# First version of a hand-synchronised two-layer LoRA-mixture kernel with folded weights and split float32r products

A Trainium2 kernel in raw Bass, reviewed for correctness before it was run.

## The reference

~~~python
import numpy as np
import jax
import jax.numpy as jnp
def _softmax(x, axis=-1):
    return jax.nn.softmax(x, axis=axis)
def _gelu(x):
    return jax.nn.gelu(x, approximate=True)
def _silu(x):
    return jax.nn.silu(x)
def _sigmoid(x):
    return jax.nn.sigmoid(x)
def _layernorm(x, axis=-1, eps=1e-05):
    m = jnp.mean(x, axis=axis, keepdims=True)
    v = jnp.var(x, axis=axis, keepdims=True)
    return (x - m) / jnp.sqrt(v + eps)
def _scatter_add(tgt, idx, src, axis=0):
    return tgt.at[idx].add(src)
def _segment_sum(src, seg, n):
    return jax.ops.segment_sum(src, seg, n)
kernel_name = 'mk_adaln_ffn_d1_seqx_r4_418668'
def setup_inputs(seed: int=0):
    np.random.seed(seed)
    _w = jnp.asarray
    def _rec_inputs():
        import jax
        import jax.numpy as jnp
        _rk = jax.random.key(seed)
        x = -0.000125 + 0.9999 * jax.random.normal(jax.random.fold_in(_rk, 1), (32, 64, 1024), jnp.float32)
        _lenS = 64 - jax.random.randint(jax.random.fold_in(_rk, 7), (32,), 0, max(1, 64 // 4) + 1, jnp.int32)
        _lenS2 = 64 - jax.random.randint(jax.random.fold_in(_rk, 8), (32,), 0, max(1, 64 // 4) + 1, jnp.int32)
        itok_B_0_7 = jax.random.randint(jax.random.fold_in(_rk, 11), (32,), 0, 8, jnp.int32)
        return (x, itok_B_0_7)
    x, itok_B_0_7 = _rec_inputs()
    def _L0_cond_setup():
        import jax, jax.numpy as jnp
        import numpy as np
        TOP_K = 2
        LANG_BIAS = 5.0
        SCALING = 32.0 / 16.0
        LANGUAGE_PAD_ID = -1
        key = jax.random.key(seed)
        ks = jax.random.split(key, 6)
        B, T, D, O, E, R = (4, 512, 1024, 1024, 8, 16)
        x = jax.random.normal(ks[0], (B, T, D), dtype=jnp.float32)
        language_ids = jax.random.randint(ks[1], (B,), 0, E).astype(jnp.int64)
        W = jax.random.normal(ks[2], (O, D), dtype=jnp.float32) * (1.0 / np.sqrt(D))
        Wr = jax.random.normal(ks[3], (E, D), dtype=jnp.float32) * (1.0 / np.sqrt(D))
        A = jax.random.normal(ks[4], (E, R, D), dtype=jnp.float32) * (1.0 / np.sqrt(D))
        Bm = jax.random.normal(ks[5], (O, R), dtype=jnp.float32) * 0.0
        Bm = jnp.broadcast_to(Bm, (E, O, R)) + jax.random.normal(ks[5], (E, O, R), dtype=jnp.float32) * 0.02
        return {'x': x, 'language_ids': language_ids, 'W': W, 'Wr': Wr, 'A': A, 'B': Bm}
    _L0_cond_all = _L0_cond_setup()
    _L0_cond_in = {k: v for k, v in _L0_cond_all.items() if k in ('W', 'Wr', 'A', 'B')}
    del _L0_cond_all
    def _L0_ffn_setup():
        import jax, jax.numpy as jnp
        import numpy as np
        SCALE = 16.0 / 8.0
        key = jax.random.key(seed)
        ks = jax.random.split(key, 6)
        B, S, IN, OUT, E, R = (4, 512, 1024, 1024, 4, 8)
        x = jax.random.normal(ks[0], (B, S, IN), dtype=jnp.float32)
        W = jax.random.normal(ks[1], (OUT, IN), dtype=jnp.float32) * 0.02
        b = jax.random.normal(ks[2], (OUT,), dtype=jnp.float32) * 0.02
        A = jax.random.normal(ks[3], (E, R, IN), dtype=jnp.float32) * 0.02
        Bm = jax.random.normal(ks[4], (E, OUT, R), dtype=jnp.float32) * 0.02
        Wr = jax.random.normal(ks[5], (E, IN), dtype=jnp.float32) * 0.02
        return {'x': x, 'W': W, 'b': b, 'A': A, 'Bm': Bm, 'Wr': Wr}
    _L0_ffn_all = _L0_ffn_setup()
    _L0_ffn_in = {k: v for k, v in _L0_ffn_all.items() if k in ('W', 'b', 'A', 'Bm', 'Wr')}
    del _L0_ffn_all
    return {'x': x, 'itok_B_0_7': itok_B_0_7, 'L0_cond_W': _L0_cond_in['W'], 'L0_cond_Wr': _L0_cond_in['Wr'], 'L0_cond_A': _L0_cond_in['A'], 'L0_cond_B': _L0_cond_in['B'], 'L0_ffn_W': _L0_ffn_in['W'], 'L0_ffn_b': _L0_ffn_in['b'], 'L0_ffn_A': _L0_ffn_in['A'], 'L0_ffn_Bm': _L0_ffn_in['Bm'], 'L0_ffn_Wr': _L0_ffn_in['Wr']}
def reference(x, itok_B_0_7, L0_cond_W, L0_cond_Wr, L0_cond_A, L0_cond_B, L0_ffn_W, L0_ffn_b, L0_ffn_A, L0_ffn_Bm, L0_ffn_Wr):
    import jax
    import jax.numpy as jnp
    def _L0_cond_ref(x, language_ids, W, Wr, A, B):
        import jax, jax.numpy as jnp
        import numpy as np
        TOP_K = 2
        LANG_BIAS = 5.0
        SCALING = 32.0 / 16.0
        LANGUAGE_PAD_ID = -1
        base = jnp.einsum('btd,od->bto', x, W)
        E = Wr.shape[0]
        logits = jnp.einsum('btd,ed->bte', x.astype(jnp.float32), Wr.astype(jnp.float32))
        expert_targets = language_ids
        valid = expert_targets >= 0
        tgt = jnp.where(valid, expert_targets, 0)
        bias = jax.nn.one_hot(tgt, E, dtype=logits.dtype) * LANG_BIAS
        bias = jnp.where(valid[:, None], bias, 0.0)
        logits = logits + bias[:, None, :]
        topw, topi = jax.lax.top_k(logits, TOP_K)
        weights = jax.nn.softmax(topw, axis=-1)
        gates = jnp.sum(jax.nn.one_hot(topi, E, dtype=weights.dtype) * weights[..., None], axis=-2)
        gates = gates.astype(x.dtype)
        h = jnp.einsum('btd,erd->bter', x, A)
        lora_out = jnp.einsum('bter,bte,eor->bto', h, gates, B)
        return base + SCALING * lora_out
    def _L0_ffn_ref(x, W, b, A, Bm, Wr):
        import jax, jax.numpy as jnp
        import numpy as np
        SCALE = 16.0 / 8.0
        base_out = jnp.einsum('bsi,oi->bso', x, W) + b
        gates = jax.nn.softmax(jnp.einsum('bsi,ei->bse', x, Wr), axis=-1)
        proj_r = jnp.einsum('bsi,eri->bser', x, A)
        lora_out = jnp.einsum('bser,eor->bseo', proj_r, Bm)
        lora_mix = jnp.einsum('bse,bseo->bso', gates * SCALE, lora_out)
        return base_out + lora_mix
    x = x + _L0_ffn_ref(_L0_cond_ref(x, itok_B_0_7, L0_cond_W, L0_cond_Wr, L0_cond_A, L0_cond_B), L0_ffn_W, L0_ffn_b, L0_ffn_A, L0_ffn_Bm, L0_ffn_Wr)
    return x
_drawn_inputs = setup_inputs
def setup_inputs(seed=0):
    import zlib
    import numpy as np
    out = dict(_drawn_inputs(seed))
    spreads = {}
    factors = {'L0_cond_Wr': 6.978, 'L0_ffn_b': 3.315, 'L0_ffn_Wr': 3.433}
    for name, (base, spread) in spreads.items():
        noise = np.random.default_rng([zlib.crc32(name.encode()), seed]).standard_normal(out[name].shape)
        drawn = base * np.exp(spread * noise) if base else spread * noise
        out[name] = jnp.asarray(drawn.astype(out[name].dtype))
    for name, factor in factors.items():
        out[name] = (out[name] * factor).astype(out[name].dtype)
    return out
~~~

## The kernel

A first version; none has passed the check yet.

The kernel multiplies the two dense layers together once on chip, so that each 128-token tile needs a single contraction against a folded matrix; the residual enters as an added identity. Every float32 operand is split into a float32r high part and low part, and three products recover close to float32 precision. ScalarE makes the high parts, except that of `v`, and VectorE the low parts, while TensorE contracts tile t+1 with the two small LoRA steps of tile t woven between its K chunks. All five engines are ordered by explicit semaphores, and token loads, PSUM pairs and output rows are double-buffered by tile parity.

~~~python
import concourse.bass as bass
from concourse import mybir
from contextlib import ExitStack
def adaln_ffn_kernel(nc, head, fold_tail, tokens, gate_proj, mix_rows, language, out):
    F32 = mybir.dt.float32
    F32R = mybir.dt.float32r
    I32 = mybir.dt.int32
    U32 = mybir.dt.uint32
    ALU = mybir.AluOpType
    ACT = mybir.ActivationFunctionType
    AX = mybir.AxisListType
    P = 128
    D = out.shape[1]
    KC = D // P
    TILES = out.shape[0] // P
    HALF = 512
    E1 = 8
    ER1 = gate_proj.shape[2] - E1
    R1 = ER1 // E1
    MCOLS = head.shape[2] - 3 * P
    SMALL2 = MCOLS - D
    E2 = 4
    ER2 = SMALL2 - E2
    R2 = ER2 // E2
    SMALL = SMALL2 + ER1 + E1
    COLS = D + SMALL
    MIX = mix_rows.shape[0]
    LANG_BIAS = 5.0
    HEAD_W = MCOLS + 3 * P
    HEAD_TILES = 3
    PAIRED = KC + 1 - HEAD_TILES
    PROJ_AT, LOGIT_AT = SMALL2, SMALL2 + ER1
    GATE_LOAD, MIX_LOAD, PAIR_LOAD = KC, KC + 1, KC + 2
    ctx = ExitStack()
    with ctx:
        def sb(name, shape, dt=F32):
            return ctx.enter_context(nc.sbuf_tensor(name, shape, dt))
        def sem(name):
            return ctx.enter_context(nc.semaphore(name))
        c_high = sb("c_high", [P, 1 + KC, COLS], F32R)
        c_low = sb("c_low", [P, 1 + KC, COLS], F32R)
        st_high = sb("st_high", [P, 4, KC, P], F32R)
        st_low = sb("st_low", [P, 4, KC, P], F32R)
        stage = sb("stage", [P, 2, HEAD_W])
        mix = sb("mix", [MIX, D], F32R)
        mix_is_low = sb("mix_is_low", [P, 1])
        mix_sign = sb("mix_sign", [P, 1])
        ident = sb("ident", [P, P])
        ident_r = sb("ident_r", [P, P], F32R)
        lang_i = sb("lang_i", [P, TILES], I32)
        lang_f = sb("lang_f", [P, TILES])
        expert_no = sb("expert_no", [P, E1])
        lang_bias = sb("lang_bias", [P, TILES, E1])
        logits = sb("logits", [P, E1])
        top = sb("top", [P, E1])
        top_at = sb("top_at", [P, E1], U32)
        top_at_f = sb("top_at_f", [P, 2])
        pair_exp = sb("pair_exp", [P, 1])
        pair_half = sb("pair_half", [P, 1])
        pair_scale = sb("pair_scale", [P, 1])
        gate_second = sb("gate_second", [P, E1])
        gates = sb("gates", [P, E1])
        u = sb("u", [P, ER1])
        ut_high = sb("ut_high", [P, P], F32R)
        ut_low = sb("ut_low", [P, P], F32R)
        neg_max = sb("neg_max", [P, 1])
        y_exp = sb("y_exp", [P, E2])
        y_sum = sb("y_sum", [P, 1])
        y_half = sb("y_half", [P, 1])
        y_scale = sb("y_scale", [P, 1])
        v = sb("v", [P, ER2])
        v_rows = sb("v_rows", [P, MIX])
        vt = sb("vt", [MIX, P], F32R)
        with nc.sbuf_tensor("m_high", [P, KC, MCOLS], F32R) as m_high, \
                nc.sbuf_tensor("m_low", [P, KC, MCOLS], F32R) as m_low:
            pass
        rows = sb("rows", [P, 2, D])
        wide = ctx.enter_context(nc.psum_tensor("wide", [P, 3, D], F32))
        narrow = ctx.enter_context(nc.psum_tensor("narrow", [P, 2, HALF], F32))
        ut_psum = wide[:, 2, 0:P]
        vt_psum = wide[0:MIX, 2, HALF:HALF + P]
        staged = [sem("staged_0"), sem("staged_1")]
        lang_here = sem("lang_here")
        ident_zero = sem("ident_zero")
        ident_made = sem("ident_made")
        ident_rounded = sem("ident_rounded")
        mask_zero = sem("mask_zero")
        mask_made = sem("mask_made")
        mask_sign = sem("mask_sign")
        expert_made = sem("expert_made")
        high_made = sem("high_made")
        low_made = sem("low_made")
        mix_tmp = sem("mix_tmp")
        contracted = sem("contracted")
        fold_high = sem("fold_high")
        banks_free = [sem("banks_free_0"), sem("banks_free_1"), sem("banks_free_2")]
        folded = sem("folded")
        vec = sem("vec")
        carried = sem("carried")
        top_ready = sem("top_ready")
        pair_exp_ready = sem("pair_exp_ready")
        u_ready = sem("u_ready")
        u_turned = sem("u_turned")
        ut_high_ready = sem("ut_high_ready")
        ut_low_ready = sem("ut_low_ready")
        y_small_ready = sem("y_small_ready")
        neg_max_ready = sem("neg_max_ready")
        y_exp_ready = sem("y_exp_ready")
        v_high_ready = sem("v_high_ready")
        v_ready = sem("v_ready")
        v_turned = sem("v_turned")
        vt_ready = sem("vt_ready")
        z_ready = sem("z_ready")
        left_ready = sem("left_ready")
        right_ready = sem("right_ready")
        rows_free = [sem("rows_free_0"), sem("rows_free_1")]
        def high_bits(t):
            return t.bitcast(F32)
        block = ctx.enter_context(nc.Block())
        SLOT = (3, 0)
        NARROW = (1, 0)
        JT = PAIRED // 2
        @block.sync
        def _(sp):
            def stage_is_free(n):
                sp.wait_ge(low_made, n - 1)
            def into_stage(par, src, width, rows_=P):
                sp.dma_start(stage[0:rows_, par, 0:width], src).then_inc(staged[par], 16)
            for k in range(KC):
                if k >= 2:
                    stage_is_free(k)
                into_stage(k % 2, head[k], HEAD_W)
            stage_is_free(GATE_LOAD)
            into_stage(GATE_LOAD % 2, gate_proj.rearrange("p k c -> p (k c)"), KC * (ER1 + E1))
            stage_is_free(MIX_LOAD)
            into_stage(MIX_LOAD % 2, mix_rows, D, MIX)
            for q in range(PAIRED):
                stage_is_free(PAIR_LOAD + q)
                into_stage(q % 2, fold_tail[q], D)
            for t in range(2):
                stage_is_free(PAIR_LOAD + PAIRED + t)
                into_stage(t, tokens[t], D)
            def store(j, par, t):
                sp.wait_ge(left_ready, t + 1)
                sp.wait_ge(right_ready, t + 1)
                sp.dma_start(out[bass.ds(t * P, P), :], rows[:, par, :]).then_inc(rows_free[par], 16)
            with sp.Fori(0, TILES // 2 - 1) as j:
                stage_is_free(PAIR_LOAD + PAIRED + 2 + 2 * j)
                into_stage(0, tokens[2 * j + 2], D)
                store(j, 0, 2 * j)
                stage_is_free(PAIR_LOAD + PAIRED + 3 + 2 * j)
                into_stage(1, tokens[2 * j + 3], D)
                store(j, 1, 2 * j + 1)
            store(TILES // 2 - 1, 0, TILES - 2)
            store(TILES // 2 - 1, 1, TILES - 1)
            sp.wait_ge(rows_free[0], 16 * (TILES // 2) + 1)
            sp.wait_ge(rows_free[1], 16 * (TILES // 2) + 1)
        @block.gpsimd
        def _(pool):
            nc.gpsimd.memset(ident[:, :], 0.0).then_inc(ident_zero, 1)
            pool.wait_ge(ident_zero, 1)
            nc.gpsimd.affine_select(out=ident[:, :], in_=ident[:, :], compare_op=ALU.not_equal, fill=1.0,
                                    base=0, pattern=[[-1, P]], channel_multiplier=1).then_inc(ident_made, 1)
            nc.gpsimd.iota(expert_no[:, :], pattern=[[1, E1]], base=0, channel_multiplier=0,
                           allow_small_or_imprecise_dtypes=True).then_inc(expert_made, 1)
            nc.gpsimd.memset(mix_is_low[:, :], 0.0).then_inc(mask_zero, 1)
            pool.wait_ge(mask_zero, 1)
            nc.gpsimd.memset(mix_is_low[ER2:2 * ER2, :], 1.0).then_inc(mask_zero, 1)
            pool.wait_ge(mask_zero, 2)
            nc.gpsimd.affine_select(out=mix_is_low[:, :], in_=mix_is_low[:, :], compare_op=ALU.not_equal, fill=1.0,
                                    base=-(MIX - 1), pattern=[[0, 1]], channel_multiplier=1).then_inc(mask_made, 1)
            pool.wait_ge(mask_made, 1)
            nc.gpsimd.tensor_scalar(mix_sign[:, :], mix_is_low[:, :], -2.0, 1.0, ALU.mult, ALU.add).then_inc(mask_sign, 1)
        @block.scalar
        def _(act):
            act.dma_start(lang_i[:, :], language).then_inc(lang_here, 16)
            def copy(out_, in_):
                return nc.scalar.activation(out_, in_, ACT.Copy)
            for k in range(KC):
                act.wait_ge(staged[k % 2], 16 * (k // 2 + 1))
                copy(st_high[:, 0:HEAD_TILES, k, :],
                     stage[:, k % 2, MCOLS:HEAD_W].rearrange("p (s c) -> p s c", c=P))
                copy(m_high[:, k, :], stage[:, k % 2, 0:MCOLS]).then_inc(high_made, 1)
            act.wait_ge(staged[GATE_LOAD % 2], 16 * (GATE_LOAD // 2 + 1))
            copy(c_high[:, 1:1 + KC, MCOLS:COLS],
                 stage[:, GATE_LOAD % 2, 0:KC * (ER1 + E1)].rearrange("p (k c) -> p k c", k=KC)).then_inc(high_made, 1)
            act.wait_ge(staged[MIX_LOAD % 2], 16 * (MIX_LOAD // 2 + 1))
            copy(mix[:, :], stage[0:MIX, MIX_LOAD % 2, 0:D]).then_inc(high_made, 1)
            def round_tile(j, par):
                act.wait_ge(staged[par], 16 * (PAIR_LOAD // 2 + 1) + 16 * j)
                copy(st_high[:, SLOT[par], :, :].rearrange("p k c -> p (k c)"),
                     stage[:, par, 0:D]).then_inc(high_made, 1)
            def fold_piece(dst, src):
                copy(dst, src).then_inc(fold_high, 1)
            round_tile(0, 0)
            for s in range(HEAD_TILES):
                act.wait_ge(contracted, s + 1)
                for h in range(2):
                    fold_piece(c_high[:, s, h * HALF:(h + 1) * HALF], wide[:, s, h * HALF:(h + 1) * HALF])
            fold_piece(c_high[:, 0:HEAD_TILES, D:MCOLS],
                       narrow[:, 0, 0:HEAD_TILES * SMALL2].rearrange("p (s c) -> p s c", c=SMALL2))
            def fold_out(j, par):
                s = 2 * j + par + HEAD_TILES
                act.wait_ge(contracted, s + 1)
                for h in range(2):
                    fold_piece(c_high[:, s, h * HALF:(h + 1) * HALF], wide[:, par, h * HALF:(h + 1) * HALF])
                fold_piece(c_high[:, s, D:MCOLS], narrow[:, NARROW[par], 0:SMALL2])
            with act.Fori(0, JT) as j:
                act.wait_ge(contracted, 2 * j + HEAD_TILES)
                round_tile(j, 1)
                fold_out(j, 0)
                round_tile(j + 1, 0)
                fold_out(j, 1)
            def next_tile(j, par):
                act.wait_ge(contracted, 2 * j + par + HEAD_TILES - 1)
                round_tile(j, par)
            def finish(t, j, par, with_next):
                act.wait_ge(top_ready, t + 1)
                nc.scalar.activation(pair_exp[:, :], top[:, 0:1], ACT.Exp, bias=top[:, 1:2],
                                     scale=-1.0).then_inc(pair_exp_ready, 1)
                if with_next:
                    next_tile(JT + j + 1, par)
                act.wait_ge(u_turned, t + 1)
                copy(ut_high[:, :], ut_psum).then_inc(ut_high_ready, 1)
                act.wait_ge(neg_max_ready, t + 1)
                nc.scalar.activation(y_exp[:, :], narrow[:, NARROW[par], 0:E2], ACT.Exp, bias=neg_max[:, 0:1],
                                     accum_out=y_sum[:, :]).then_inc(y_exp_ready, 1)
                act.wait_ge(v_turned, t + 1)
                copy(vt[:, :], vt_psum).then_inc(vt_ready, 1)
                act.wait_ge(z_ready, t + 1)
                act.wait_ge(rows_free[par], 16 * j + 1)
                copy(rows[:, par, 0:HALF], wide[:, par, 0:HALF])\
                    .then_inc(left_ready, 1)
                act.wait_ge(left_ready, t + 1)
                act.sem_inc(banks_free[par], 1)
            next_tile(JT, 1)
            with act.Fori(0, TILES // 2 - 1) as j:
                finish(2 * j, j, 0, True)
                finish(2 * j + 1, j, 1, True)
            finish(TILES - 2, TILES // 2 - 1, 0, False)
            finish(TILES - 1, TILES // 2 - 1, 1, False)
        @block.vector
        def _(dve):
            dve.wait_ge(ident_made, 1)
            nc.vector.tensor_copy(ident_r[:, :], ident[:, :]).then_inc(ident_rounded, 1)
            for par in range(2):
                nc.vector.memset(v_rows[:, 3 * ER2 + par:3 * ER2 + par + 1], 1.0).then_inc(rows_free[par], 1)
            def low_part(dst, src, high):
                return nc.vector.tensor_tensor(dst, src, high_bits(high), ALU.subtract)
            for k in range(KC):
                dve.wait_ge(high_made, k + 1)
                low_part(st_low[:, 0:HEAD_TILES, k, :],
                         stage[:, k % 2, MCOLS:HEAD_W].rearrange("p (s c) -> p s c", c=P),
                         st_high[:, 0:HEAD_TILES, k, :])
                low_part(m_low[:, k, :], stage[:, k % 2, 0:MCOLS], m_high[:, k, :]).then_inc(low_made, 1)
            dve.wait_ge(high_made, GATE_LOAD + 1)
            low_part(c_low[:, 1:1 + KC, MCOLS:COLS],
                     stage[:, GATE_LOAD % 2, 0:KC * (ER1 + E1)].rearrange("p (k c) -> p k c", k=KC),
                     c_high[:, 1:1 + KC, MCOLS:COLS]).then_inc(low_made, 1)
            dve.wait_ge(high_made, MIX_LOAD + 1)
            dve.wait_ge(mask_sign, 1)
            staged_mix = stage[0:MIX, MIX_LOAD % 2, 0:D]
            nc.vector.tensor_scalar(staged_mix, staged_mix, mix_is_low[0:MIX, 0:1], None, ALU.mult).then_inc(mix_tmp, 1)
            dve.wait_ge(mix_tmp, 1)
            nc.vector.scalar_tensor_tensor(out=mix[:, :], in0=high_bits(mix[:, :]), scalar=mix_sign[0:MIX, 0:1],
                                           in1=staged_mix, op0=ALU.mult, op1=ALU.add).then_inc(low_made, 1)
            dve.wait_ge(lang_here, 16)
            dve.wait_ge(expert_made, 1)
            nc.vector.tensor_copy(lang_f[:, :], lang_i[:, :]).then_inc(vec, 1)
            dve.wait_ge(vec, 1)
            nc.vector.tensor_tensor(lang_bias[:, :, :], lang_f[:, :].unsqueeze(2).to_broadcast([P, TILES, E1]),
                                    expert_no[:, :].unsqueeze(1).to_broadcast([P, TILES, E1]),
                                    ALU.is_equal).then_inc(vec, 1)
            dve.wait_ge(vec, 2)
            nc.vector.tensor_scalar(lang_bias[:, :, :], lang_bias[:, :, :], LANG_BIAS, None, ALU.mult).then_inc(vec, 1)
            VEC_START = 3
            def low_tile(j, par, n):
                dve.wait_ge(high_made, n + 1)
                low_part(st_low[:, SLOT[par], :, :].rearrange("p k c -> p (k c)"), stage[:, par, 0:D],
                         st_high[:, SLOT[par], :, :].rearrange("p k c -> p (k c)")).then_inc(low_made, 1)
            low_tile(0, 0, PAIR_LOAD)
            piece = 0
            for s in range(HEAD_TILES):
                for h in range(2):
                    piece += 1
                    dve.wait_ge(fold_high, piece)
                    last = low_part(c_low[:, s, h * HALF:(h + 1) * HALF], wide[:, s, h * HALF:(h + 1) * HALF],
                                    c_high[:, s, h * HALF:(h + 1) * HALF])
                if s < 2:
                    last.then_inc(banks_free[s], 1)
            piece += 1
            dve.wait_ge(fold_high, piece)
            low_part(c_low[:, 0:HEAD_TILES, D:MCOLS],
                     narrow[:, 0, 0:HEAD_TILES * SMALL2].rearrange("p (s c) -> p s c", c=SMALL2),
                     c_high[:, 0:HEAD_TILES, D:MCOLS]).then_inc(banks_free[2], 1)
            HEAD_PIECES = piece
            def fold_out(j, par):
                s = 2 * j + par + HEAD_TILES
                for h in range(2):
                    dve.wait_ge(fold_high, 6 * j + HEAD_PIECES + 3 * par + h + 1)
                    low_part(c_low[:, s, h * HALF:(h + 1) * HALF], wide[:, par, h * HALF:(h + 1) * HALF],
                             c_high[:, s, h * HALF:(h + 1) * HALF])
                dve.wait_ge(fold_high, 6 * j + HEAD_PIECES + 3 * par + 3)
                low_part(c_low[:, s, D:MCOLS], narrow[:, NARROW[par], 0:SMALL2],
                         c_high[:, s, D:MCOLS]).then_inc(banks_free[par], 1)
            with dve.Fori(0, JT) as j:
                low_tile(j, 1, 2 * j + PAIR_LOAD + 1)
                fold_out(j, 0)
                low_tile(j + 1, 0, 2 * j + PAIR_LOAD + 2)
                fold_out(j, 1)
            STEPS = 11
            def finish(t, j, par, with_next):
                nb = NARROW[par]
                base = STEPS * t + VEC_START
                step = [0]
                def link(ins):
                    step[0] += 1
                    ins.then_inc(vec, 1)
                    dve.wait_ge(vec, base + step[0])
                dve.wait_ge(contracted, t + KC + 2)
                link(nc.vector.tensor_tensor(logits[:, :], narrow[:, nb, LOGIT_AT:LOGIT_AT + E1],
                                             lang_bias[:, t, :], ALU.add))
                dve.sem_inc(carried, 1)
                link(nc.vector.max(top[:, :], logits[:, :]))
                dve.sem_inc(carried, 1)
                nc.vector.max_index(top_at[:, :], top[:, :], logits[:, :]).then_inc(top_ready, 1)
                dve.wait_ge(top_ready, t + 1)
                link(nc.vector.tensor_copy(top_at_f[:, :], top_at[:, 0:2]))
                dve.wait_ge(pair_exp_ready, t + 1)
                link(nc.vector.tensor_scalar(pair_half[:, :], pair_exp[:, :], 0.5, 0.5, ALU.mult, ALU.add))
                nc.vector.reciprocal(pair_scale[:, :], pair_half[:, :])
                link(nc.vector.tensor_scalar(gate_second[:, :], expert_no[:, :], top_at_f[:, 1:2], pair_exp[:, 0:1],
                                             ALU.is_equal, ALU.mult))
                link(nc.vector.scalar_tensor_tensor(out=gates[:, :], in0=expert_no[:, :], scalar=top_at_f[:, 0:1],
                                                    in1=gate_second[:, :], op0=ALU.is_equal, op1=ALU.add))
                nc.vector.scalar_tensor_tensor(
                    out=u[:, :].rearrange("p (e r) -> p e r", e=E1),
                    in0=narrow[:, nb, PROJ_AT:PROJ_AT + ER1].rearrange("p (e r) -> p e r", e=E1),
                    scalar=pair_scale[:, 0:1], in1=gates[:, :].unsqueeze(2).to_broadcast([P, E1, R1]),
                    op0=ALU.mult, op1=ALU.mult).then_inc(u_ready, 1)
                if with_next:
                    low_tile(j + 1, par, t + PAIR_LOAD + PAIRED + 2)
                dve.wait_ge(ut_high_ready, t + 1)
                low_part(ut_low[:, :], ut_psum, ut_high[:, :]).then_inc(ut_low_ready, 1)
                dve.wait_ge(y_small_ready, t + 1)
                nc.vector.tensor_reduce(neg_max[:, :], narrow[:, nb, 0:E2], AX.X, ALU.max,
                                        negate=True).then_inc(neg_max_ready, 1)
                dve.wait_ge(y_exp_ready, t + 1)
                link(nc.vector.tensor_scalar(y_half[:, :], y_sum[:, :], 0.5, None, ALU.mult))
                link(nc.vector.reciprocal(y_scale[:, :], y_half[:, :]))
                link(nc.vector.scalar_tensor_tensor(
                    out=v[:, :].rearrange("p (e r) -> p e r", e=E2),
                    in0=narrow[:, nb, E2:SMALL2].rearrange("p (e r) -> p e r", e=E2),
                    scalar=y_scale[:, 0:1], in1=y_exp[:, :].unsqueeze(2).to_broadcast([P, E2, R2]),
                    op0=ALU.mult, op1=ALU.mult))
                link(nc.vector.tensor_copy(
                    v_rows[:, 0:2 * ER2].bitcast(F32R).rearrange("p (a c) -> p a c", a=2),
                    v[:, :].unsqueeze(1).to_broadcast([P, 2, ER2])))
                link(nc.vector.tensor_tensor(v_rows[:, 2 * ER2:3 * ER2], v[:, :], v_rows[:, 0:ER2], ALU.subtract))
                assert step[0] == STEPS, step
                dve.sem_inc(v_ready, 1)
                dve.wait_ge(z_ready, t + 1)
                dve.wait_ge(rows_free[par], 16 * j + 1)
                nc.vector.tensor_copy(rows[:, par, HALF:D], wide[:, par, HALF:D]).then_inc(right_ready, 1)
                dve.wait_ge(right_ready, t + 1)
                dve.sem_inc(banks_free[par], 1)
            low_tile(0, 1, PAIR_LOAD + PAIRED + 1)
            with dve.Fori(0, TILES // 2 - 1) as j:
                finish(2 * j, j, 0, True)
                finish(2 * j + 1, j, 1, True)
            finish(TILES - 2, TILES // 2 - 1, 0, False)
            finish(TILES - 1, TILES // 2 - 1, 1, False)
        @block.tensor
        def _(pe):
            def mm(out_, lhs, rhs, start=False, stop=False):
                return nc.tensor.matmul(out_, lhs, rhs, start=start, stop=stop, skip_group_check=True)
            def products(slot, k, banks, cols, high, low, narrow_start):
                for lhs, rhs, first in ((st_high, high, True), (st_high, low, False), (st_low, high, False)):
                    for dst, a, b in ((banks[0], 0, HALF), (banks[1], HALF, D), (banks[2], D, cols)):
                        opens = k == 0 and first and (narrow_start or a < D)
                        last = mm(dst, lhs[:, slot, k, :], rhs[:, a:b], start=opens,
                                  stop=k == KC - 1 and lhs is st_low)
                return last
            pe.wait_ge(ident_rounded, 1)
            for k in range(KC):
                pe.wait_ge(low_made, k + 1)
                for s in range(HEAD_TILES):
                    last = products(s, k, (wide[:, s, 0:HALF], wide[:, s, HALF:D],
                                           narrow[:, 0, s * SMALL2:(s + 1) * SMALL2]),
                                    MCOLS, m_high[:, k, :], m_low[:, k, :], s == 0)
                    if k == KC - 1:
                        if s > 0:
                            last = mm(wide[:, s, (s - 1) * P:s * P], ident_r[:, :], ident_r[:, :])
                        last.then_inc(contracted, 1)
            pe.wait_ge(banks_free[2], 1)
            def fold_tile(j, par):
                pe.wait_ge(low_made, 2 * j + PAIR_LOAD + par + 1)
                pe.wait_ge(banks_free[par], j + 1)
                for k in range(KC):
                    products(SLOT[par], k, (wide[:, par, 0:HALF], wide[:, par, HALF:D],
                                            narrow[:, NARROW[par], 0:SMALL2]),
                             MCOLS, m_high[:, k, :], m_low[:, k, :], True)
                d = 2 * j + par + HEAD_TILES - 1
                mm(wide[:, par, bass.ds(d * P, P)], ident_r[:, :], ident_r[:, :]).then_inc(contracted, 1)
            with pe.Fori(0, JT) as j:
                fold_tile(j, 0)
                fold_tile(j, 1)
            def contract(t, j, par, between):
                pe.wait_ge(low_made, t + PAIR_LOAD + PAIRED + 1)
                pe.wait_ge(banks_free[par], 2 * j + JT + 1)
                for k in range(KC):
                    last = products(SLOT[par], k, (wide[:, par, 0:HALF], wide[:, par, HALF:D],
                                                   narrow[:, NARROW[par], 0:SMALL]),
                                    COLS, c_high[:, 1 + k, :], c_low[:, 1 + k, :], True)
                    if k == KC - 1:
                        last.then_inc(contracted, 1)
                    if k in between:
                        between[k]()
            def turn_u(t, par):
                pe.wait_ge(u_ready, t + 1)
                nc.tensor.transpose(ut_psum, u[:, :], ident[:, :]).then_inc(u_turned, 1)
            def lora_u(t, par):
                pe.wait_ge(ut_high_ready, t + 1)
                pe.wait_ge(ut_low_ready, t + 1)
                parts = ((ut_high, c_high), (ut_high, c_low), (ut_low, c_high))
                for lhs, rhs in parts:
                    last = mm(narrow[:, NARROW[par], 0:SMALL2], lhs[:, :], rhs[:, 0, D:MCOLS])
                last.then_inc(y_small_ready, 1)
                for lhs, rhs in parts:
                    for h in range(2):
                        mm(wide[:, par, h * HALF:(h + 1) * HALF], lhs[:, :], rhs[:, 0, h * HALF:(h + 1) * HALF])
            def turn_v(t, par):
                pe.wait_ge(v_ready, t + 1)
                nc.tensor.transpose(vt_psum, v_rows[:, :], ident[:, :]).then_inc(v_turned, 1)
            def lora_v(t, par):
                pe.wait_ge(vt_ready, t + 1)
                for h in range(2):
                    last = mm(wide[:, par, h * HALF:(h + 1) * HALF], vt[:, :], mix[:, h * HALF:(h + 1) * HALF])
                last.then_inc(z_ready, 1)
            def finishing(t, par):
                return {1: lambda: turn_u(t, par), 3: lambda: lora_u(t, par),
                        5: lambda: turn_v(t, par), 6: lambda: lora_v(t, par)}
            contract(0, 0, 0, {KC - 2: lambda: pe.wait_ge(banks_free[1], JT + 1)})
            with pe.Fori(0, TILES // 2 - 1) as j:
                contract(2 * j + 1, j, 1, finishing(2 * j, 0))
                contract(2 * j + 2, j + 1, 0, finishing(2 * j + 1, 1))
            contract(TILES - 1, TILES // 2 - 1, 1, finishing(TILES - 2, 0))
            for part in finishing(TILES - 1, 1).values():
                part()
def kernel(**inputs):
    import numpy as np
    import concourse.bacc as bacc
    from concourse.bass_utils import run_bass_kernel_spmd
    P = 128
    x = np.asarray(inputs["x"])
    batch, seq, D = x.shape
    KC = D // P
    tokens = batch * seq
    tiles = tokens // P
    W, Wr, A, B = (np.asarray(inputs["L0_cond_" + n]) for n in ("W", "Wr", "A", "B"))
    Wf, bf, Af, Bm, Wrf = (np.asarray(inputs["L0_ffn_" + n]) for n in ("W", "b", "A", "Bm", "Wr"))
    m_t = np.concatenate([Wf, Wrf, Af.reshape(-1, D)], axis=0).T
    b_t = B.transpose(1, 0, 2).reshape(D, -1)
    head = np.concatenate([m_t, b_t, W[:, :2 * P]], axis=1).reshape(KC, P, -1)
    fold_tail = W[:, 2 * P:].reshape(KC, P, KC - 2, P).transpose(2, 1, 0, 3).reshape(KC - 2, P, D)
    x_t = x.reshape(tiles, P, KC, P).transpose(0, 3, 2, 1).reshape(tiles, P, D)
    gate_proj = np.concatenate([A.reshape(-1, D), Wr], axis=0).T.reshape(KC, P, -1).transpose(1, 0, 2)
    bm_t = Bm.transpose(0, 2, 1).reshape(-1, D)
    mix_rows = np.concatenate([bm_t, bm_t, bm_t, bf[None], bf[None]], axis=0)
    language = np.repeat(np.asarray(inputs["itok_B_0_7"]), seq).reshape(tiles, P).T
    arrays = dict(head=head, fold_tail=fold_tail, tokens=x_t, gate_proj=gate_proj, mix_rows=mix_rows,
                  language=language)
    arrays = {n: np.ascontiguousarray(a) for n, a in arrays.items()}
    nc = bacc.Bacc("TRN2", target_bir_lowering=False, num_devices=1)
    args = [nc.dram_tensor(n, a.shape, mybir.dt.from_np(a.dtype), kind="ExternalInput").ap()
            for n, a in arrays.items()]
    out = nc.dram_tensor("out", (tokens, D), mybir.dt.float32, kind="ExternalOutput").ap()
    adaln_ffn_kernel(nc, *args, out)
    r = run_bass_kernel_spmd(nc, [arrays], core_ids=[0])
    return r.results[0]["out"].reshape(batch, seq, D)
~~~

## The check

The check is the build for the chip, then a run in the instruction-level simulator with its race detector on. The run must end, and the outputs must be finite and agree with the reference within bounds. The ways it can end:

A. it passes
B. a data race: two accesses to the same memory (SBUF, PSUM or DRAM) that nothing orders, a PSUM bank conflict among them
C. a semaphore race: a wait that different increments can meet, or an increment or clear that is not ordered with a wait and can change what the wait sees
D. deadlock or hang: instructions wait on each other for ever, whether the build finds the cycle, the simulator stops, or the run times out
E. NaN or inf turns up in an output or on the way
F. wrong values: finite, but they differ from the reference by more than the check allows
G. a read of memory that was never written or still holds another tile's data, or an access out of bounds
H. the build refuses the kernel: no space, an operand or instruction that the hardware rules do not allow, or a check of the builder such as low-precision accumulation
I. the chip stops the program with an error

## The review, before the run

Sizes: D=1024, KC=8, TILES=16, MCOLS=1060, SMALL2=36, COLS=1196, MIX=98, PAIRED=6, JT=3.

**Space.** `c_high`/`c_low` take 86,112 B per partition, `st_*` 32,768, `stage` 11,552, `mix` 4,096, the small tensors about 4.5 KB and `m_*` 67,840. That is about 207 KB, under the roughly 208 KiB (212,992 B) the Trainium skill's SBUF page leaves usable. `rows` reuses the start of `m_high`. Its first writes follow `z_ready`, which TensorE raises after its last fold matmul. PSUM is 6+2 banks, exactly full.

**Stage loads.** Load n waits `low_made >= n-1`, so load n-2 has been consumed. Head, gate, mix, pair and token loads are 0–7, 8, 9, 10–15 and 16–31. `round_tile` waits `96+16j`. The last value is 256, matching 16 loads per parity. One DMA per semaphore is in flight at a time.

**high_made / low_made.** Both reach 10 after the mix load; `high_made` reaches 11 after `round_tile(0, 0)` and `low_made` after `low_tile(0, 0, PAIR_LOAD)`. VectorE waits n+1 for load n throughout; tile t+2 needs `t+19`, which matches.

**contracted.** The head gives 3, the folds 9, and tile t gives t+10. VectorE's `t + KC + 2` and ScalarE's `2*j + par + HEAD_TILES - 1` with j offset by JT+1 agree. These waits also free the `st_high`/`st_low` slot.

**fold_high.** 7 pieces, then 6 per trip; VectorE's `6*j + HEAD_PIECES + 3*par + ...` follows in ScalarE's order.

**banks_free.** Head 1 plus 3 folds gives 4, then two per tile; TensorE waits `2*j+JT+1`, that is 4, 6, …, 18. ScalarE and VectorE both increment it in unordered fashion. The wait always needs every increment then possible, since the next ones depend on that wait. `c[:, 8]` is guarded by the extra `banks_free[1] >= 4` after k=6.

**rows_free.** One increment from a memset, then 16 per store; waits are `16*j+1` and finally 129. This departs from the Trainium skill's DMA page, which wants a dedicated semaphore starting at 0. Arithmetically, a partial DMA count can never meet the wait, and the first store is ordered after the memset.

**vec.** Three at setup and 11 links per finish; `assert step[0] == STEPS` holds.

**PSUM banks.** Parity 0 uses wide 0 and narrow 1; parity 1 uses wide 1 and narrow 0; the transposes use banks 4 and 5. Narrow reads chain VectorE → TensorE → VectorE → ScalarE → VectorE through `u_ready`, `y_small_ready`, `neg_max_ready` and `y_exp_ready`. The two output halves lie in different banks. In folds, VectorE reads a bank only after ScalarE has finished with it.

**Written bits.** The three head groups in narrow bank 0 open only at s=0; s=1 and s=2 find cleared bits and overwrite, which the skill's PSUM page allows for disjoint columns. LoRA and identity matmuls accumulate without `start`.

**Reuse across tiles.** `ut_*`, `vt`, `u`, `v_rows`, `top`, `pair_exp`, `neg_max` and `y_*` are each rewritten only after a wait implying the reader finished. `lang_bias` has no direct wait on its third increment, but the low_made → contracted chain orders it.

**Deadlock.** Load t+2 sits behind store t-1, whose `left_ready`/`right_ready` need `lora_v(t-1)`, issued at k=6 of contract(t). That precedes finish(t), so no cycle exists.

**Layout and maths.** `head`, `fold_tail`, `x_t`, (e r) ordering, identity block `s-1`, both scale factors of 2 and the bias rows 96/97 are right. Rows 32–63 and 97 of `mix` become low parts. `c_high[:, 0, MCOLS:]` is never written and never read.

**Numerics.** Only low×low is dropped. A flipped second expert needs a near tie, which is unlikely over 2048 tokens.

**Least trust.** The shared-producer semaphores `rows_free` and `banks_free`, if the detector is stricter than counting. After that come builder limits: the register-addressed PSUM output `wide[:, par, bass.ds(d * P, P)]`, and `m_high` used after its scope closes.

A 0.62, B 0.07, C 0.07, D 0.03, E 0.02, F 0.06, G 0.02, H 0.10, I 0.01

Forecast: A.

## The result

The version passed the check.

## Why

The version passed, so what follows is a reading of the code. No version with a part removed is shown, and every slip below is "not run".

**The hand-over from folding to tokens.** TensorE opens token tile 0 with `pe.wait_ge(banks_free[par], 2 * j + JT + 1)`, which is `banks_free[0] >= 4`. That count is one from the head plus three folds, and the last of them covers `c_low[:, 7]`. Slot 8 is written later, by `fold_out(j, 1)` on VectorE's last fold trip. The `low_made` wait does not cover it, because VectorE runs `low_tile(j + 1, 0, ...)` before that `fold_out`. The line `{KC - 2: lambda: pe.wait_ge(banks_free[1], JT + 1)}` closes the gap after k=6, before k=7 reads slot 8. Without it, that read would be unordered.

**PSUM written bits.** Three head groups share narrow bank 0. Only s=0 opens in that bank, through `narrow_start or a < D` with `s == 0` passed in. The groups s=1 and s=2 find cleared bits in their own columns and overwrite. Had each s opened, the clears at s=1 and s=2 would have made s=0's k=1 product replace its k=0 sum. The numbers would be finite and wrong, and `skip_group_check=True` is passed on these matmuls.

**Semaphores with two producers.** `banks_free[par]` takes one increment from ScalarE and one from VectorE per token tile. The waits 4, 6, … 18 each need every increment possible at that moment, so order between the two does not matter. `rows_free` starts from the memsets of the ones columns in `v_rows`, and each store adds 16. The wait `16 * j + 1` therefore needs the full store. Without the memset's increment the first wait could never be met.

**Completion before a bare increment.** `dve.sem_inc(v_ready, 1)` comes after a `link`, which ends in `dve.wait_ge(vec, base + step[0])`. The bare `banks_free` increments at the end of each `finish` follow waits on `left_ready` and `right_ready`. The eleven links match `STEPS = 11`, which the code asserts.

**The unlinked reciprocal.** `nc.vector.reciprocal(pair_scale[:, :], pair_half[:, :])` has no increment. Two linked VectorE instructions, each waited on, stand between it and the product that reads `pair_scale`.

**Shared SBUF.** `rows` is allocated after `m_high` and `m_low` are released, so by that order it takes the first 8,192 bytes of `m_high`. Its first write waits on `z_ready`, which TensorE raises after its last fold matmul. The named tensors without `rows` come to about 206,850 bytes, and 8,192 more would exceed the roughly 212,992 that the review counts as usable. By that count, the reuse is what makes the kernel fit.

**PSUM sharing.** For a token tile, the narrow bank is first read after `contracted`, and then hands over through `u_ready`, `y_small_ready`, `neg_max_ready` and `y_exp_ready`. The two output copies read different banks.

**Progress.** In SP's order, the load of tile t+2 follows the store of tile t-1. That store needs `lora_v(t-1)`, which TensorE issues after k=6 of tile t and which does not need tile t+2.

**Numbers.** Three of four split products are kept for the main contraction and for both LoRA steps. The evidence gives no error figure, so the margin against the bounds is unknown. It also does not tell which of these orderings the race detector would have flagged if missing.

## On a chip

The pass does not show the timing overlap of ScalarE, VectorE and TensorE on PSUM, the chip's own float32r rounding and Exp error, or whether the float32r splits leave near-tied experts in the same order. This rests on the code alone; no chip run is shown.

## The review in hindsight

The forecast was right. The step that decided it was counting each shared semaphore to its final value and asking what else could meet the wait: "The wait always needs every increment then possible". Together with "`c[:, 8]` is guarded by the extra `banks_free[1] >= 4` after k=6", this closed the places most likely to race.

Two real gaps remain. The reuse paragraph clears `ut_*`, `vt`, `u`, `v_rows` and others in one sentence without quoting the waits. The review also never names the patterns in which one increment stands for several instructions, such as the unlinked `reciprocal` into `pair_scale` or the head's `low_part` into `st_low`. These rest on in-order completion within an engine, and a line on each would have supported the low chance given to B.

The builder doubts, `wide[:, par, bass.ds(d * P, P)]` and `m_high` used after its scope, were left open at 0.10 for H. The pass settles both in the kernel's favour for the build and the simulator.

## What to carry to other kernels

When two producers raise one semaphore, check that each wait needs every increment possible at that moment, and that each increment follows the completion of the work it stands for. Where a pipeline changes phase, list the last buffer written before the change and find the wait that covers exactly that buffer, since an earlier count may stop one short. When several accumulation groups share a PSUM bank, count which matmul clears the written bits and confirm that no later one clears them again mid-sum.
